# A change to a kernel

A Trainium2 kernel in raw Bass. Each change is traced through the code before it is run; then its result is given, and at the end why.

## The inputs

From the reference program:

~~~python
kernel_name = 'mk_metaformer_d1_conv_nchw256_r2_8085ef'
_drawn_inputs = setup_inputs
def setup_inputs(seed: int=0):
    np.random.seed(seed)
    _w = jnp.asarray
    def _rec_inputs():
        import jax
        import jax.numpy as jnp
        _gk = jax.random.key(seed)
        x = -0.0005153 + 1.001 * jax.random.normal(jax.random.fold_in(_gk, 1), (4, 128, 56, 56), jnp.float32)
        return x
    x = _rec_inputs()
    def _L0_conv_setup():
        import jax, jax.numpy as jnp
        import numpy as np
        B, C, G, K, S, P, R = (4, 128, 16, 7, 1, 3, 4)
        H = W = 56
        key = jax.random.key(seed)
        k1, k2, k3 = jax.random.split(key, 3)
        x = jax.random.normal(k1, (B, C, H, W), jnp.float32)
        reduce_w = jax.random.normal(k2, (C // R, C), jnp.float32) * 0.05
        reduce_b = jnp.zeros((C // R,), jnp.float32)
        span_w = jax.random.normal(k3, (K * K * G, C // R), jnp.float32) * 0.05
        span_b = jnp.zeros((K * K * G,), jnp.float32)
        return {'x': x, 'reduce_w': reduce_w, 'reduce_b': reduce_b, 'span_w': span_w, 'span_b': span_b}
    _L0_conv_all = _L0_conv_setup()
    _L0_conv_in = {k: v for k, v in _L0_conv_all.items() if k in ('reduce_w', 'reduce_b', 'span_w', 'span_b')}
    del _L0_conv_all
    def _L0_ffn_setup():
        import jax, jax.numpy as jnp
        import numpy as np
        N_EXPERTS = 8
        TOP_K = 2
        key = jax.random.key(seed)
        ks = jax.random.split(key, 5)
        B, T, C, E, H = (8, 1024, 128, 8, 341)
        scale = 1.0 / np.sqrt(C)
        return {'x': jax.random.normal(ks[0], (B, T, C), dtype=jnp.float32), 'router_w': jax.random.normal(ks[1], (E, C), dtype=jnp.float32) * scale, 'w1': jax.random.normal(ks[2], (E, H, C), dtype=jnp.float32) * scale, 'w2': jax.random.normal(ks[3], (E, C, H), dtype=jnp.float32) * (1.0 / np.sqrt(H)), 'w3': jax.random.normal(ks[4], (E, H, C), dtype=jnp.float32) * scale}
    _L0_ffn_all = _L0_ffn_setup()
    _L0_ffn_in = {k: v for k, v in _L0_ffn_all.items() if k in ('router_w', 'w1', 'w2', 'w3')}
    del _L0_ffn_all
    return {'x': x, 'L0_conv_reduce_w': _L0_conv_in['reduce_w'], 'L0_conv_reduce_b': _L0_conv_in['reduce_b'], 'L0_conv_span_w': _L0_conv_in['span_w'], 'L0_conv_span_b': _L0_conv_in['span_b'], 'L0_ffn_router_w': _L0_ffn_in['router_w'], 'L0_ffn_w1': _L0_ffn_in['w1'], 'L0_ffn_w2': _L0_ffn_in['w2'], 'L0_ffn_w3': _L0_ffn_in['w3']}
def setup_inputs(seed=0):
    import zlib
    import numpy as np
    out = dict(_drawn_inputs(seed))
    spreads = {'L0_conv_reduce_b': (0.0, 0.1), 'L0_conv_span_b': (0.0, 0.1)}
    factors = {}
    for name, (base, spread) in spreads.items():
        noise = np.random.default_rng([zlib.crc32(name.encode()), seed]).standard_normal(out[name].shape)
        drawn = base * np.exp(spread * noise) if base else spread * noise
        out[name] = jnp.asarray(drawn.astype(out[name].dtype))
    for name, factor in factors.items():
        out[name] = (out[name] * factor).astype(out[name].dtype)
    return out
~~~

## The kernel

This version passes the check below. Parts that the changes do not touch are left out, as marked.

~~~python
from contextlib import ExitStack
import concourse.bass as bass
from concourse import mybir
F32 = mybir.dt.float32
F32R = mybir.dt.float32r
U32 = mybir.dt.uint32
ALU = mybir.AluOpType
ACT = mybir.ActivationFunctionType
AX = mybir.AxisListType.X
B, C, H, W = 4, 128, 56, 56
GROUPS, KS, PAD, RED = 16, 7, 3, 32
EXPERTS, HID = 8, 341
LN_C_EPS, LN_T_EPS, GATE_EPS = 1e-6, 1e-5, 1e-9
ROWS = 8
N = ROWS * W
SUBS, SUB = 4, N // 4
PER_IMG = H // ROWS
TILES = B * PER_IMG
PW = W + 2 * PAD
IMG = (H + 2 * PAD) * PW
CPE = 3
HC = -(-HID // CPE)
CH = EXPERTS * CPE
PAIRS = [(dy * PW + dx, 1) for dy in range(KS) for dx in (0, 2, 4)] + [(dy * PW + 6, PW) for dy in (0, 2, 4)]
SINGLE = 6 * PW + 6
TAPS = len(PAIRS) + 1
TAP_ORDER = [(dy * KS + dx + i) for dy in range(KS) for dx in (0, 2, 4) for i in (0, 1)] + [
    (dy + i) * KS + 6 for dy in (0, 2, 4) for i in (0, 1)] + [KS * KS - 1]
BY_VECTOR = (1, 6, 11, 16, 19, 22)
BY_POOL = [u for u in range(TAPS - 1) if u not in BY_VECTOR]
V_SUMS = len(BY_VECTOR) - 1
PRING = 5
POOL_OPS = len(BY_POOL) - 1 + 2
GW = 72
STEPS = CH
UNITS_AT = {s: [] for s in range(STEPS)}
_u = 0
for _s in range(1, STEPS):
    for _ in range(2 if _s in (9, 17) else 1):
        UNITS_AT[_s].append(_u)
        _u += 1
assert _u == TAPS
LAG = 2
BANK_AT = {s: [] for s in range(STEPS)}
BANK_AT[0].append(("conv", "h"))
BANK_AT[1].append(("ffn", "gates_t"))
BANK_AT[4].append(("ln2", "x1_t"))
BANK_AT[5].append(("ln1", "x_t"))
BANK_AT[11].append(("ln2", "xn2"))
BANK_AT[12].append(("ln2", "logits"))
BANK_AT[14].append(("ln1", "xn"))
for _e in range(EXPERTS):
    BANK_AT[CPE * _e + 2].append(("ffn", f"gate{_e}"))
AHEAD = {"ln1": 4, "conv": 2, "ln2": 1, "ffn": 0, "tail": -1}
def bodies():
    out = []
    for t in range(-4, TILES + 1):
        stages = tuple(s for s, a in AHEAD.items() if 0 <= t + a < TILES)
        first = t == 0 or t + AHEAD["conv"] == 0 or t + AHEAD["ln2"] == 0 or t + AHEAD["ln1"] == 0
        if out and out[-1][2] == stages and not out[-1][3] and not first:
            out[-1][1] = t + 1
        else:
            out.append([t, t + 1, stages, first])
    return [(a, b, s) for a, b, s, _ in out]
def bank_uses(stages):
    return [name for s in range(STEPS) for stage, name in BANK_AT[s] if stage in stages]
def build(nc, x, w_red, b_red, w_span, router, w1, w3, w2, ident, select, iota, out):
    with ExitStack() as ctx:
        def sb(name, shape, dt=F32):
            return ctx.enter_context(nc.sbuf_tensor(name, shape, dt))
        def psum(name, shape):
            return ctx.enter_context(nc.psum_tensor(name, shape, F32))
        def sem(name):
            return ctx.enter_context(nc.semaphore(name))
        kern_ps = psum("kern_ps", [C, 2, 2, 512])
        h1_ps = psum("h1_ps", [C, 512])
        h3_ps = psum("h3_ps", [C, 512])
        y_ps = psum("y_ps", [C, 512])
        bank = psum("bank", [C, 512])
        w1_hi, w1_lo = sb("w1_hi", [C, CH * HC], F32R), sb("w1_lo", [C, CH * HC], F32R)
        w3_hi, w3_lo = sb("w3_hi", [C, CH * HC], F32R), sb("w3_lo", [C, CH * HC], F32R)
        w2_sb = sb("w2_sb", [HC, CH, C])
        span = sb("span", [98, KS * KS * C], F32R)
        red_sb = sb("red_sb", [C, 3 * RED])
        bred_sb = sb("bred_sb", [3 * RED, 1])
# ... lines 86 to 90 left out
        minus_half = sb("minus_half", [SUB, SUBS])
        euler = sb("euler", [SUB, SUBS * EXPERTS])
        xn = sb("xn", [C, 2 * IMG])
        x_ln = sb("x_ln", [C, N])
        x_res = sb("x_res", [C, N])
        h_stack = sb("h_stack", [98, N], F32R)
        h_full = sb("h_full", [2 * RED, N])
        prod = sb("prod", [C, PRING, 2 * N])
        prod_v = sb("prod_v", [C, 2 * N])
        acc_p = sb("acc_p", [C, 2 * N])
        acc_v = sb("acc_v", [C, 2 * N])
        single = sb("single", [C, N])
        tok = {k: sb(f"tok_{k}", [SUB, SUBS, C]) for k in ("ln1", "ln2")}
        stats = {k: sb(f"stats_{k}", [SUB, SUBS, 6]) for k in ("ln1", "ln2")}
        mv = {k: sb(f"mv_{k}", [SUB, SUBS, 2]) for k in ("ln1", "ln2")}
        veps = {k: sb(f"veps_{k}", [SUB, SUBS]) for k in ("ln1", "ln2")}
        rstd = {k: sb(f"rstd_{k}", [SUB, SUBS]) for k in ("ln1", "ln2")}
        shift = {k: sb(f"shift_{k}", [SUB, SUBS]) for k in ("ln1", "ln2")}
        logits = sb("logits", [SUB, SUBS, EXPERTS])
        lmax = sb("lmax", [SUB, SUBS])
# ... lines 111 to 126 left out
        nothing = sb("nothing", [1, 1])
        x1 = sb("x1", [C, N])
        x1_p = sb("x1_p", [C, N])
        x1_res = sb("x1_res", [C, N])
        xn2 = sb("xn2", [C, N])
        xf_hi, xf_lo = sb("xf_hi", [C, N], F32R), sb("xf_lo", [C, N], F32R)
        silu = sb("silu", [HC, 2, N])
        hid = sb("hid", [HC, 3, N])
        gate_b = sb("gate_b", [C, 2, N])
        gy = sb("gy", [C, 2, N])
        y_acc = sb("y_acc", [C, N])
        y_out = sb("y_out", [C, N])
        s_const = sem("s_const")
        s_w2_in = sem("s_w2_in")
        s_stage = [sem(f"s_stage{i}") for i in range(PRING)]
        s_piece_hi = sem("s_piece_hi")
# ... lines 143 to 146 left out
        s_bank = sem("s_bank")
        s_bank_out = sem("s_bank_out")
        s_x_ln = sem("s_x_ln")
        s_x_res = sem("s_x_res")
        s_ln = {k: sem(f"s_{k}_v") for k in ("ln1", "ln2")}
        s_rstd = {k: sem(f"s_{k}_rstd") for k in ("ln1", "ln2")}
        s_tok = {k: sem(f"s_{k}_tok") for k in ("ln1", "ln2")}
        s_h_lo = sem("s_h_lo")
        s_kern = sem("s_kern")
# ... lines 156 to 162 left out
        s_gate_lo = sem("s_gate_lo")
        s_xf_hi = sem("s_xf_hi")
        s_xf_lo = sem("s_xf_lo")
        s_h1 = sem("s_h1")
        s_silu = sem("s_silu")
        s_h3 = sem("s_h3")
        s_hid = sem("s_hid")
        s_w2 = sem("s_w2")
        s_gy = sem("s_gy")
        s_y = sem("s_y")
        s_out = sem("s_out")
        RT = 17
        NCONST = 6
        span_pieces = [("span", i) for i in range(KS)]
        w_pieces = [(w, i) for w in ("w1", "w3") for i in range(4)]
        PIECES = span_pieces + w_pieces
        WCOLS = CH * HC // 4
        SCOLS = KS * C
        def w_pieces_in(t):
            if isinstance(t, int) and t in (-4, -3):
                n = len(w_pieces) // 2
                return range(len(span_pieces) + (t + 4) * n, len(span_pieces) + (t + 5) * n)
            return range(0)
        def after(eng, s, per, tile, k):
            v = tile * per + k
            if not isinstance(v, int) or v > 0:
                eng.wait_ge(s, v)
        def after_apart(s, per, tile, k):
            after(nc.vector, s, per, tile, k)
            nc.vector.memset(nothing[:], 0.0)
        def run(eng, body):
            base = 0
            for first, end, stages in bodies():
# ... lines 196 to 201 left out
                base += uses * (end - first)
        def bank_count(stages, base, name):
            return base + bank_uses(stages).index(name) + 1
        def xn_at(tile):
            return ((tile // PER_IMG) % 2) * IMG + (tile % PER_IMG) * (ROWS * PW)
        def window(start, pair_step=None):
            pdim = list(xn[:, 0:1].ap[0])
            dims = ([[pair_step, 2]] if pair_step else []) + [[PW, ROWS], [1, W]]
            return bass.AP(tensor=xn[:, 0:1].tensor, offset=start, ap=[pdim] + dims)
        def rows(ap):
            return ap.rearrange("p (r w) -> p r w", w=W)
        def pair_rows(ap):
            return ap.rearrange("p (i r w) -> p i r w", i=2, w=W)
        block = ctx.enter_context(nc.Block())
        @block.sync
        def _(sp):
# ... lines 218 to 229 left out
            for i in range(len(span_pieces)):
                load_piece(i)
            def body(t, stages, base):
                if "ln1" in stages:
                    after(sp, s_tok["ln1"], 1, t + AHEAD["ln1"], 0)
                    sp.dma_start(x_ln[:], x[:, bass.ds((t + AHEAD["ln1"]) * N, N)]).then_inc(s_x_ln, 16)
                for i in w_pieces_in(t):
                    load_piece(i)
                if isinstance(t, int) and t == -3:
                    sp.dma_start(w2_sb[:].rearrange("p a b -> p (a b)"), w2).then_inc(s_w2_in, 16)
                if "conv" in stages:
                    after(sp, s_accp, POOL_OPS, t + AHEAD["conv"], 0)
                    sp.dma_start(x_res[:], x[:, bass.ds((t + AHEAD["conv"]) * N, N)]).then_inc(s_x_res, 16)
                if "tail" in stages:
                    after(sp, s_y, EXPERTS, t - 1, EXPERTS)
# ... lines 245 to 248 left out
        def _(pe):
            mm = nc.tensor.matmul
            def body(t, stages, base):
                f, c = t, t + AHEAD["conv"]
                used = [0]
                def take_bank():
                    v = base + used[0]
                    if not isinstance(v, int) or v > 0:
                        pe.wait_ge(s_bank_out, v)
                    used[0] += 1
                def bank_use(stage, name):
                    take_bank()
                    if name == "h":
                        i = mm(bank[0:3 * RED, 0:N], red_sb[:], window(xn_at(c) + PAD * PW + PAD), start=True, stop=True)
                    elif name in ("x_t", "x1_t"):
                        if name == "x_t":
                            after(pe, s_x_ln, 16, t + AHEAD["ln1"], 16)
                        else:
                            after(pe, s_x1, 3, t + AHEAD["ln2"], 3)
                        src = x_ln if name == "x_t" else x1
                        for k in range(SUBS):
                            i = nc.tensor.transpose(bank[0:SUB, k * C:(k + 1) * C], src[:, k * SUB:(k + 1) * SUB], ident_sb[:])
                    elif name in ("xn", "xn2"):
                        after(pe, s_tok[stage], 1, t + AHEAD[stage], 1)
                        for k in range(SUBS):
                            i = nc.tensor.transpose(bank[:, k * SUB:(k + 1) * SUB], tok[stage][:, k, :], ident_sb[0:SUB, 0:SUB])
                    elif name == "logits":
                        for k in range(SUBS):
                            i = mm(bank[0:SUB, k * EXPERTS:(k + 1) * EXPERTS], xn2[:, k * SUB:(k + 1) * SUB], router_sb[:],
                                   start=True, stop=True)
                    elif name == "gates_t":
                        after(pe, s_rt, RT, f, RT)
                        for k in range(SUBS):
                            i = nc.tensor.transpose(bank[0:GW, k * SUB:(k + 1) * SUB], gates[:, k, :], ident_sb[0:SUB, 0:SUB])
                    else:
                        e = int(name[4:])
                        if e == 0:
                            after(pe, s_gate_lo, 1, f, 1)
                        i = mm(bank[:, 0:N], select_sb[:, e * C:(e + 1) * C], gate_t[:], start=True, stop=True)
                    i.then_inc(s_bank, 1)
                def unit(u):
                    if u == 0:
                        after(pe, s_h_lo, 1, c, 1)
                        after(pe, s_prod, TAPS, c, 0)
                    elif u >= 2:
                        after(pe, s_prod, TAPS, c, u - 1)
                    for i in range(2 if u < TAPS - 1 else 1):
                        k = 2 * u + i
                        last = mm(kern_ps[:, u % 2, i, 0:N], span[:, k * C:(k + 1) * C], h_stack[:], start=True, stop=True)
                    last.then_inc(s_kern, 1)
                def hidden(j, ps, hi, lo, done):
                    a, b = j * HC, (j + 1) * HC
                    mm(ps[0:HC, 0:N], hi[:, a:b], xf_hi[:], start=True, stop=False)
                    mm(ps[0:HC, 0:N], hi[:, a:b], xf_lo[:], start=False, stop=False)
                    mm(ps[0:HC, 0:N], lo[:, a:b], xf_hi[:], start=False, stop=True).then_inc(done, 1)
                def down(tile, j):
                    after(pe, s_hid, CH, tile, j + 1)
                    if j % CPE == 0:
                        after(pe, s_gy, EXPERTS, tile, j // CPE)
                    mm(y_ps[:, 0:N], w2_sb[:, j, :], hid[:, j % 3, :], start=j % CPE == 0,
                       stop=j % CPE == CPE - 1).then_inc(s_w2, 1)
                if isinstance(t, int) and t == 0:
                    pe.wait_ge(s_piece_lo, len(PIECES))
                    pe.wait_ge(s_w2_in, 16)
                for j in range(STEPS):
                    if j == 0 and "conv" in stages:
                        bank_use("conv", "h")
                    if j == 0 and "tail" in stages:
                        down(f - 1, CH - LAG)
                    if "ffn" in stages:
                        if j == 0:
                            after(pe, s_xf_lo, 1, f, 1)
                        after(pe, s_silu, CH, f, j)
                        hidden(j, h1_ps, w1_hi, w1_lo, s_h1)
                    if "conv" in stages:
                        for u in UNITS_AT[j]:
                            unit(u)
                    if j == 1 and "tail" in stages:
                        down(f - 1, CH - 1)
                    if j >= LAG and "ffn" in stages:
                        down(f, j - LAG)
                    if "ffn" in stages:
                        after(pe, s_hid, CH, f, j)
                        hidden(j, h3_ps, w3_hi, w3_lo, s_h3)
                    for stage, name in BANK_AT[j]:
                        if stage in stages and name != "h":
                            bank_use(stage, name)
            pe.wait_ge(s_const, 16 * NCONST)
            pe.wait_ge(s_sel, 1)
            pe.wait_ge(s_set, 2)
            pe.wait_ge(s_setp, 2)
            pe.wait_ge(s_piece_lo, len(span_pieces))
            run(pe, body)
        @block.scalar
        def _(act):
            act_f = nc.scalar.activation
            def high_parts(i):
                kind, k = PIECES[i]
                act.wait_ge(s_stage[i % PRING], 16 * (i // PRING + 1))
                if kind == "span":
                    act_f(span[:, k * SCOLS:(k + 1) * SCOLS], prod[0:98, i % PRING, 0:SCOLS], ACT.Copy).then_inc(s_piece_hi, 1)
                else:
                    dst = (w1_hi if kind == "w1" else w3_hi)[:, k * WCOLS:(k + 1) * WCOLS]
                    act_f(dst, prod[:, i % PRING, 0:WCOLS], ACT.Copy).then_inc(s_piece_hi, 1)
            for i in range(len(span_pieces)):
                high_parts(i)
            act.wait_ge(s_const, 16 * NCONST)
            act_f(select_sb[:], select_raw[:], ACT.Copy).then_inc(s_sel, 1)
            act.wait_ge(s_setp, 2)
            def body(t, stages, base):
                f, c = t, t + AHEAD["conv"]
                used = [0]
                def bank_use(stage, name):
                    used[0] += 1
                    act.wait_ge(s_bank, base + used[0])
                    if name == "h":
                        act_f(h_full[RED:2 * RED, :], bank[RED:2 * RED, 0:N], ACT.Identity, bias=bred_sb[RED:2 * RED, 0:1])
                        i = act_f(h_stack[0:3 * RED, :], bank[0:3 * RED, 0:N], ACT.Identity, bias=bred_sb[:, 0:1])
                    elif name in ("x_t", "x1_t"):
                        i = act_f(tok[stage][:], bank[0:SUB, :].rearrange("p (a b) -> p a b", a=SUBS), ACT.Copy)
                    elif name == "xn":
                        dst = window(xn_at(t + AHEAD["ln1"]) + PAD * PW + PAD)
                        i = act_f(dst, rows(bank[:, 0:N]), ACT.Copy)
                    elif name == "xn2":
                        after(act, s_xf_lo, 1, t + AHEAD["ln2"], 0)
                        i = act_f(xn2[:], bank[:, 0:N], ACT.Copy)
                    elif name == "logits":
                        i = act_f(logits[:], bank[0:SUB, 0:SUBS * EXPERTS].rearrange("p (a b) -> p a b", a=SUBS), ACT.Copy)
                    elif name == "gates_t":
                        act_f(gate_f[:], bank[0:40, 0:N], ACT.Copy)
                        i = act_f(gate_t[:], bank[0:40, 0:N], ACT.Copy)
                    else:
                        e = int(name[4:])
                        after(act, s_gy, EXPERTS, f, e - 1)
                        i = act_f(gate_b[:, e % 2, :], bank[:, 0:N], ACT.Copy)
                    i.then_inc(s_bank_out, 1)
                def normalise(stage, tile):
                    after(act, s_ln[stage], 4, tile, 4)
                    for k in range(SUBS):
                        i = act_f(tok[stage][:, k, :], tok[stage][:, k, :], ACT.Identity,
                                  bias=shift[stage][:, k:k + 1], scale=rstd[stage][:, k:k + 1])
                    i.then_inc(s_tok[stage], 1)
                for j in range(STEPS):
                    if j == 0 and "ffn" in stages:
                        after(act, s_h3, CH, f, 0)
                        act_f(xf_hi[:], xn2[:], ACT.Copy).then_inc(s_xf_hi, 1)
                    if j == 0 and "conv" in stages:
                        bank_use("conv", "h")
                    if "ffn" in stages:
                        after(act, s_h1, CH, f, j + 1)
                        after(act, s_hid, CH, f, j - 1)
                        act_f(silu[:, j % 2, :], h1_ps[0:HC, 0:N], ACT.Silu).then_inc(s_silu, 1)
                    for stage, name in BANK_AT[j]:
                        if stage in stages and name != "h":
                            bank_use(stage, name)
                    if j == 6:
                        for i in w_pieces_in(t):
                            high_parts(i)
                    if j == 9 and "ln2" in stages:
                        normalise("ln2", t + AHEAD["ln2"])
                    if j == 11 and "ln1" in stages:
                        normalise("ln1", t + AHEAD["ln1"])
                    if j == STEPS - 1 and "ln2" in stages:
                        after(act, s_y, EXPERTS, t, 1)
                        act_f(x1_res[:], x1[:], ACT.Copy).then_inc(s_x1_res, 1)
            run(act, body)
        @block.vector
        def _(dve):
            v = nc.vector
            v.memset(h_stack[96:98, :].bitcast(F32), 1.0).then_inc(s_set, 1)
            v.memset(gates[:], 0.0).then_inc(s_set, 1)
            def low_parts(i):
# ... lines 421 to 423 left out
                if kind == "span":
                    hi = span[64:97, k * SCOLS:(k + 1) * SCOLS]
                    v.tensor_tensor(hi, prod[64:97, i % PRING, 0:SCOLS], hi.bitcast(F32), ALU.subtract).then_inc(s_piece_lo, 1)
                else:
                    hi, lo = (w1_hi, w1_lo) if kind == "w1" else (w3_hi, w3_lo)
                    v.tensor_tensor(lo[:, k * WCOLS:(k + 1) * WCOLS], prod[:, i % PRING, 0:WCOLS],
                                    hi[:, k * WCOLS:(k + 1) * WCOLS].bitcast(F32), ALU.subtract).then_inc(s_piece_lo, 1)
            for i in range(len(span_pieces)):
                low_parts(i)
# ... lines 433 to 435 left out
            def body(t, stages, base):
                f, c, l = t, t + AHEAD["conv"], t + AHEAD["ln2"]
                def ln(stage, k, name, eps):
                    tile = t + AHEAD[stage]
                    if k == 0:
                        dve.wait_ge(s_bank_out, bank_count(stages, base, name))
                        for q in range(SUBS):
                            i = v.bn_stats(stats[stage][:, q, :], tok[stage][:, q, :])
                    elif k == 1:
                        after_apart(s_ln[stage], 4, tile, 1)
                        for q in range(SUBS):
                            i = v.bn_aggr(mv[stage][:, q, :], stats[stage][:, q, :])
                    elif k == 2:
                        after(dve, s_ln[stage], 4, tile, 2)
                        i = v.tensor_scalar(veps[stage][:], mv[stage][:, :, 1], eps, None, ALU.add)
                    else:
                        after(dve, s_rstd[stage], 1, tile, 1)
                        i = v.scalar_tensor_tensor(out=shift[stage][:], in0=mv[stage][:, :, 0], scalar=-1.0,
                                                   in1=rstd[stage][:], op0=ALU.mult, op1=ALU.mult)
                    i.then_inc(s_ln[stage], 1)
                def router_step(k):
                    if k == 0:
                        dve.wait_ge(s_bank_out, bank_count(stages, base, "logits"))
                        i = v.tensor_reduce(lmax[:], logits[:], AX, ALU.max)
                    elif k == 2:
                        after(dve, s_exp, SUBS, l, SUBS)
                        i = v.tensor_reduce(lsum[:], lexp[:], AX, ALU.add)
                    else:
                        if k in (5, 6):
                            after_apart(s_rt, RT, l, k)
                        else:
                            after(dve, s_rt, RT, l, k)
                    if k == 1:
                        i = v.tensor_tensor(ldiff[:], logits[:], lmax[:].unsqueeze(2).broadcast_to([SUB, SUBS, EXPERTS]), ALU.subtract)
                    elif k == 3:
                        i = v.reciprocal(rsum[:], lsum[:])
                    elif k == 4:
                        i = v.tensor_tensor(probs[:], lexp[:], rsum[:].unsqueeze(2).broadcast_to([SUB, SUBS, EXPERTS]), ALU.mult)
                    elif k == 5:
                        for q in range(SUBS):
                            i = v.max(top[:, q, :], probs[:, q, :])
                    elif k == 6:
                        for q in range(SUBS):
                            i = v.max_index(top_at[:, q, :], top[:, q, :], probs[:, q, :])
                    elif k == 7:
                        i = v.tensor_copy(top_atf[:], top_at[:, :, 0:2])
                    elif k == 8:
                        i = v.tensor_tensor(gden[:], top[:, :, 0], top[:, :, 1], ALU.add)
                    elif k == 9:
                        i = v.tensor_scalar(gden[:], gden[:], GATE_EPS, None, ALU.add)
                    elif k == 10:
                        i = v.reciprocal(grec[:], gden[:])
                    elif k == 11:
                        i = v.tensor_tensor(gtop[:], top[:, :, 0:2], grec[:].unsqueeze(2).broadcast_to([SUB, SUBS, 2]), ALU.mult)
                    elif k in (12, 13):
                        i = v.tensor_tensor((hot0, hot1)[k - 12][:], iota_sb[:],
                                            top_atf[:, :, k - 12:k - 11].broadcast_to([SUB, SUBS, EXPERTS]), ALU.is_equal)
                    elif k in (14, 15):
                        hot = (hot0, hot1)[k - 14]
                        i = v.tensor_tensor(hot[:], hot[:], gtop[:, :, k - 14:k - 13].broadcast_to([SUB, SUBS, EXPERTS]), ALU.mult)
                    elif k == 16:
                        v.tensor_tensor(gates[:, :, 0:EXPERTS], hot0[:], hot1[:], ALU.add)
                        i = v.tensor_tensor(gates[:, :, 32:32 + EXPERTS], hot0[:], hot1[:], ALU.add)
                    i.then_inc(s_rt, 1)
                def unit(u):
                    after(dve, s_kern, TAPS, c, u + 1)
                    start = xn_at(c)
                    if u in BY_VECTOR:
                        k = BY_VECTOR.index(u)
                        dst = prod_v if k else acc_v
                        if k:
                            after(dve, s_accv, V_SUMS, c, k - 1)
                        else:
                            after(dve, s_x1, 3, c - 1, 1)
                        dst = dst[:]
                    else:
                        k = BY_POOL.index(u) if u < TAPS - 1 else len(BY_POOL)
                        if k >= PRING:
                            after(dve, s_accp, POOL_OPS, c, max(k - PRING, 1))
                        else:
                            after(dve, s_accp, POOL_OPS, c - 1, max(i for i in range(len(BY_POOL) + 1) if i % PRING == k))
                        dst = prod[:, k % PRING, :]
                    if u == TAPS - 1:
                        v.tensor_tensor(rows(dst[:, 0:N]), rows(kern_ps[:, u % 2, 0, 0:N]),
                                        window(start + SINGLE), ALU.mult).then_inc(s_prod, 1)
                        return
                    v.tensor_tensor(pair_rows(dst), kern_ps[:, u % 2, :, 0:N].rearrange("p i (r w) -> p i r w", w=W),
                                    window(start + PAIRS[u][0], PAIRS[u][1]), ALU.mult).then_inc(s_prod, 1)
                def own_sum(u):
                    after(dve, s_prod, TAPS, c, u + 1)
                    after(dve, s_accv, V_SUMS, c, BY_VECTOR.index(u) - 1)
                    v.tensor_tensor(acc_v[:], acc_v[:], prod_v[:], ALU.add).then_inc(s_accv, 1)
                def sum_x1(k):
                    if k == 0:
                        after(dve, s_accv, V_SUMS, l, V_SUMS)
                        after(dve, s_x1_res, 1, l, 0)
                        i = v.tensor_tensor(x1[:], acc_v[:, 0:N], acc_v[:, N:2 * N], ALU.add)
                    else:
                        after(dve, s_accp, POOL_OPS, l, POOL_OPS)
                        after(dve, s_x1, 3, l, k)
                        i = v.tensor_tensor(x1[:], x1[:], (single, x1_p)[k - 1][:], ALU.add)
                    i.then_inc(s_x1, 1)
                def gated(tile, e):
                    after(dve, s_w2, CH, tile, CPE * (e + 1))
                    after(dve, s_y, EXPERTS, tile, e - 1)
                    v.tensor_tensor(gy[:, e % 2, :], y_ps[:, 0:N], gate_b[:, e % 2, :], ALU.mult).then_inc(s_gy, 1)
                for j in range(STEPS):
                    if j == 0 and "ffn" in stages:
                        after(dve, s_xf_hi, 1, f, 1)
                        v.tensor_tensor(xf_lo[:], xn2[:], xf_hi[:].bitcast(F32), ALU.subtract).then_inc(s_xf_lo, 1)
                    if j == 0 and "conv" in stages:
                        dve.wait_ge(s_bank_out, bank_count(stages, base, "h"))
                        v.tensor_tensor(h_stack[RED:2 * RED, :], h_full[RED:2 * RED, :],
                                        h_stack[RED:2 * RED, :].bitcast(F32), ALU.subtract).then_inc(s_h_lo, 1)
                    if j == 1 and "ln2" in stages:
                        sum_x1(0)
                    if "conv" in stages:
                        for u in UNITS_AT[j]:
                            unit(u)
                    if j == 1 and "tail" in stages:
                        dve.wait_ge(s_bank_out, base)
                        gated(f - 1, EXPERTS - 1)
                    if j >= 4 and (j - 4) % CPE == 0 and "ffn" in stages:
                        e = (j - 4) // CPE
                        dve.wait_ge(s_bank_out, bank_count(stages, base, f"gate{e}"))
                        gated(f, e)
                    if "ln2" in stages:
                        if j == 3:
                            sum_x1(1)
                            sum_x1(2)
                        if j == 5:
                            ln("ln2", 0, "x1_t", LN_T_EPS)
                        if j == 6:
                            ln("ln2", 1, "x1_t", LN_T_EPS)
                        if j == 9:
                            ln("ln2", 3, "x1_t", LN_T_EPS)
                        if j in (13, 14):
                            router_step(j - 13)
                    if "ffn" in stages:
                        after(dve, s_silu, CH, f, j + 1)
                        after(dve, s_h3, CH, f, j + 1)
                        after(dve, s_w2, CH, f, j - 2)
                        v.tensor_tensor(hid[:, j % 3, :], silu[:, j % 2, :], h3_ps[0:HC, 0:N], ALU.mult).then_inc(s_hid, 1)
                    if "conv" in stages:
                        for u in UNITS_AT[j]:
                            if u in BY_VECTOR[1:]:
                                own_sum(u)
                    if j == 6 and "ln2" in stages:
                        ln("ln2", 2, "x1_t", LN_T_EPS)
                    if "ln1" in stages:
                        if j in (6, 7, 8):
                            ln("ln1", j - 6, "x_t", LN_C_EPS)
                        if j == 11:
                            ln("ln1", 3, "x_t", LN_C_EPS)
                    if j == 9:
                        for i in w_pieces_in(t):
                            low_parts(i)
                    if "ln2" in stages and j >= 18:
                        for k in range(2 + 3 * (j - 18), min(2 + 3 * (j - 17), RT)):
                            router_step(k)
                    if j == 1 and "ffn" in stages:
                        dve.wait_ge(s_bank_out, bank_count(stages, base, "gates_t"))
                        v.tensor_tensor(gate_t[32:40, :], gate_f[32:40, :], gate_t[32:40, :].bitcast(F32),
                                        ALU.subtract).then_inc(s_gate_lo, 1)
            run(dve, body)
        @block.gpsimd
        def _(pool):
# ... lines 603 to 608 left out
            def body(t, stages, base):
                f, c, l = t, t + AHEAD["conv"], t + AHEAD["ln2"]
                def rsqrt(stage):
                    after(pool, s_ln[stage], 4, t + AHEAD[stage], 3)
                    after(pool, s_tok[stage], 1, t + AHEAD[stage], 0)
                    g.tensor_tensor(rstd[stage][:], veps[stage][:], minus_half[:], ALU.pow).then_inc(s_rstd[stage], 1)
                def unit(u):
                    if u in BY_POOL[1:]:
                        after(pool, s_prod, TAPS, c, u + 1)
                        k = BY_POOL.index(u)
                        if k == 1:
                            after(pool, s_accp, POOL_OPS, c, 0)
                            g.tensor_tensor(acc_p[:], prod[:, 0, :], prod[:, 1, :], ALU.add).then_inc(s_accp, 1)
                        else:
                            after(pool, s_accp, POOL_OPS, c, k - 1)
                            g.tensor_tensor(acc_p[:], acc_p[:], prod[:, k % PRING, :], ALU.add).then_inc(s_accp, 1)
                    elif u == TAPS - 1:
                        after(pool, s_prod, TAPS, c, TAPS)
                        after(pool, s_x_res, 16, c, 16)
                        after(pool, s_x1, 3, c - 1, 3)
                        g.tensor_tensor(single[:], x_res[:], prod[:, len(BY_POOL) % PRING, 0:N], ALU.add).then_inc(s_accp, 1)
                        after(pool, s_accp, POOL_OPS, c, POOL_OPS - 2)
                        g.tensor_tensor(x1_p[:], acc_p[:, 0:N], acc_p[:, N:2 * N], ALU.add).then_inc(s_accp, 1)
                def exponentials(q):
                    after(pool, s_rt, RT, l, 2)
                    g.tensor_tensor(lexp[:, q, :], euler[:, 0:EXPERTS], ldiff[:, q, :], ALU.pow).then_inc(s_exp, 1)
                def add_expert(tile, e):
                    after(pool, s_gy, EXPERTS, tile, e + 1)
                    after(pool, s_y, EXPERTS, tile, e)
                    if e == 0:
                        after(pool, s_x1_res, 1, tile, 1)
                        i = g.tensor_tensor(y_acc[:], x1_res[:], gy[:, 0, :], ALU.add)
                    elif e < EXPERTS - 1:
                        i = g.tensor_tensor(y_acc[:], y_acc[:], gy[:, e % 2, :], ALU.add)
                    else:
                        after(pool, s_out, 16, tile, 0)
                        i = g.tensor_tensor(y_out[:], y_acc[:], gy[:, e % 2, :], ALU.add)
                    i.then_inc(s_y, 1)
                for j in range(STEPS):
                    if j == 1 and "tail" in stages:
                        add_expert(f - 1, EXPERTS - 1)
                    if j >= 4 and (j - 4) % CPE == 0 and "ffn" in stages:
                        add_expert(f, (j - 4) // CPE)
                    if j == 7 and "ln2" in stages:
                        rsqrt("ln2")
                    if j == 9 and "ln1" in stages:
                        rsqrt("ln1")
                    if "conv" in stages:
                        for u in UNITS_AT[j]:
                            unit(u)
                    if j in (14, 15) and "ln2" in stages:
                        exponentials(2 * (j - 14))
                        exponentials(2 * (j - 14) + 1)
            run(pool, body)
def kernel(x, L0_conv_reduce_w, L0_conv_reduce_b, L0_conv_span_w, L0_conv_span_b, L0_ffn_router_w,
           L0_ffn_w1, L0_ffn_w2, L0_ffn_w3):
    import numpy as np
    import concourse.bacc as bacc
    from concourse.bass_utils import run_bass_kernel_spmd
# ... lines 668 to 670 left out
    w_red = np.ascontiguousarray(np.tile(np.asarray(L0_conv_reduce_w).T, (1, 3)))
    b_red = np.ascontiguousarray(np.tile(np.asarray(L0_conv_reduce_b), 3).reshape(3 * RED, 1))
# ... lines 673 to 688 left out
    arrays = {
# ... lines 690 to 692 left out
        "iota": np.ascontiguousarray(np.broadcast_to(np.tile(np.arange(EXPERTS, dtype=f), SUBS), (SUB, SUBS * EXPERTS))),
    }
    nc = bacc.Bacc("TRN2", target_bir_lowering=False, num_devices=1)
    args = [nc.dram_tensor(f"in_{n}", a.shape, mybir.dt.from_np(a.dtype), kind="ExternalInput").ap() for n, a in arrays.items()]
    out = nc.dram_tensor("out", (C, B * H * W), F32, kind="ExternalOutput").ap()
# ... lines 698 to 702 left out
~~~

## The check

Each version is built for the chip and then run in the instruction-level simulator with its race detector on. The run must end, and the outputs must be finite and agree with the reference within bounds. A version can fail by a data race, a semaphore race, a deadlock, NaN or inf, wrong values, a read of memory that it has not written, or a refusal by the build. The simulator fills memory that was never written with NaN and refuses most reads of bytes that still belong to an earlier tile.

## Change 1, to the kernel above

~~~diff
--- before.py
+++ after.py
@@ -30,6 +30,7 @@
 BY_POOL = [u for u in range(TAPS - 1) if u not in BY_VECTOR]
 V_SUMS = len(BY_VECTOR) - 1
 PRING = 5
+HR = 3
 POOL_OPS = len(BY_POOL) - 1 + 2
 GW = 72
 STEPS = CH
@@ -40,23 +41,23 @@
         UNITS_AT[_s].append(_u)
         _u += 1
 assert _u == TAPS
-LAG = 2
+LAG = 3
 BANK_AT = {s: [] for s in range(STEPS)}
-BANK_AT[0].append(("conv", "h"))
 BANK_AT[1].append(("ffn", "gates_t"))
-BANK_AT[4].append(("ln2", "x1_t"))
-BANK_AT[5].append(("ln1", "x_t"))
+BANK_AT[5].append(("ln2", "x1_t"))
+BANK_AT[7].append(("ln1", "x_t"))
 BANK_AT[11].append(("ln2", "xn2"))
-BANK_AT[12].append(("ln2", "logits"))
+BANK_AT[13].append(("ln2", "logits"))
 BANK_AT[14].append(("ln1", "xn"))
+BANK_AT[22].append(("reduce", "h"))
 for _e in range(EXPERTS):
-    BANK_AT[CPE * _e + 2].append(("ffn", f"gate{_e}"))
-AHEAD = {"ln1": 4, "conv": 2, "ln2": 1, "ffn": 0, "tail": -1}
+    BANK_AT[min(CPE * _e + 3, STEPS - 1)].append(("ffn", f"gate{_e}"))
+AHEAD = {"ln1": 4, "reduce": 3, "conv": 2, "ln2": 1, "ffn": 0, "tail": -1}
 def bodies():
     out = []
     for t in range(-4, TILES + 1):
         stages = tuple(s for s, a in AHEAD.items() if 0 <= t + a < TILES)
-        first = t == 0 or t + AHEAD["conv"] == 0 or t + AHEAD["ln2"] == 0 or t + AHEAD["ln1"] == 0
+        first = any(t + a == 0 for a in AHEAD.values())
         if out and out[-1][2] == stages and not out[-1][3] and not first:
             out[-1][1] = t + 1
         else:
@@ -94,7 +95,7 @@
         x_ln = sb("x_ln", [C, N])
         x_res = sb("x_res", [C, N])
         h_stack = sb("h_stack", [98, N], F32R)
-        h_full = sb("h_full", [2 * RED, N])
+        h_full = sb("h_full", [3 * RED, N])
         prod = sb("prod", [C, PRING, 2 * N])
         prod_v = sb("prod_v", [C, 2 * N])
         acc_p = sb("acc_p", [C, 2 * N])
@@ -130,9 +131,11 @@
         x1_res = sb("x1_res", [C, N])
         xn2 = sb("xn2", [C, N])
         xf_hi, xf_lo = sb("xf_hi", [C, N], F32R), sb("xf_lo", [C, N], F32R)
-        silu = sb("silu", [HC, 2, N])
-        hid = sb("hid", [HC, 3, N])
+        silu = sb("silu", [HC, HR, N])
+        h3_sb = sb("h3_sb", [HC, HR, N])
+        hid = sb("hid", [HC, HR, N])
         gate_b = sb("gate_b", [C, 2, N])
+        y_sb = sb("y_sb", [C, 2, N])
         gy = sb("gy", [C, 2, N])
         y_acc = sb("y_acc", [C, N])
         y_out = sb("y_out", [C, N])
@@ -166,8 +169,11 @@
         s_h1 = sem("s_h1")
         s_silu = sem("s_silu")
         s_h3 = sem("s_h3")
+        s_h3_out = sem("s_h3_out")
+        s_h_hi = sem("s_h_hi")
         s_hid = sem("s_hid")
         s_w2 = sem("s_w2")
+        s_y_out = sem("s_y_out")
         s_gy = sem("s_gy")
         s_y = sem("s_y")
         s_out = sem("s_out")
@@ -259,7 +265,7 @@
                 def bank_use(stage, name):
                     take_bank()
                     if name == "h":
-                        i = mm(bank[0:3 * RED, 0:N], red_sb[:], window(xn_at(c) + PAD * PW + PAD), start=True, stop=True)
+                        i = mm(bank[0:3 * RED, 0:N], red_sb[:], window(xn_at(t + AHEAD["reduce"]) + PAD * PW + PAD), start=True, stop=True)
                     elif name in ("x_t", "x1_t"):
                         if name == "x_t":
                             after(pe, s_x_ln, 16, t + AHEAD["ln1"], 16)
@@ -298,40 +304,38 @@
                     last.then_inc(s_kern, 1)
                 def hidden(j, ps, hi, lo, done):
                     a, b = j * HC, (j + 1) * HC
-                    mm(ps[0:HC, 0:N], hi[:, a:b], xf_hi[:], start=True, stop=False)
-                    mm(ps[0:HC, 0:N], hi[:, a:b], xf_lo[:], start=False, stop=False)
-                    mm(ps[0:HC, 0:N], lo[:, a:b], xf_hi[:], start=False, stop=True).then_inc(done, 1)
+                    if j == 0:
+                        after(pe, s_xf_hi, 1, f, 1)
+                    mm(ps[0:HC, 0:N], lo[:, a:b], xf_hi[:], start=True, stop=False)
+                    mm(ps[0:HC, 0:N], hi[:, a:b], xf_hi[:], start=False, stop=False)
+                    if j == 0:
+                        after(pe, s_xf_lo, 1, f, 1)
+                    mm(ps[0:HC, 0:N], hi[:, a:b], xf_lo[:], start=False, stop=True).then_inc(done, 1)
                 def down(tile, j):
                     after(pe, s_hid, CH, tile, j + 1)
                     if j % CPE == 0:
-                        after(pe, s_gy, EXPERTS, tile, j // CPE)
-                    mm(y_ps[:, 0:N], w2_sb[:, j, :], hid[:, j % 3, :], start=j % CPE == 0,
+                        after(pe, s_y_out, EXPERTS, tile, j // CPE)
+                    mm(y_ps[:, 0:N], w2_sb[:, j, :], hid[:, j % HR, :], start=j % CPE == 0,
                        stop=j % CPE == CPE - 1).then_inc(s_w2, 1)
                 if isinstance(t, int) and t == 0:
                     pe.wait_ge(s_piece_lo, len(PIECES))
                     pe.wait_ge(s_w2_in, 16)
                 for j in range(STEPS):
-                    if j == 0 and "conv" in stages:
-                        bank_use("conv", "h")
-                    if j == 0 and "tail" in stages:
-                        down(f - 1, CH - LAG)
+                    if j < LAG and "tail" in stages:
+                        down(f - 1, CH - LAG + j)
                     if "ffn" in stages:
-                        if j == 0:
-                            after(pe, s_xf_lo, 1, f, 1)
                         after(pe, s_silu, CH, f, j)
                         hidden(j, h1_ps, w1_hi, w1_lo, s_h1)
                     if "conv" in stages:
                         for u in UNITS_AT[j]:
                             unit(u)
-                    if j == 1 and "tail" in stages:
-                        down(f - 1, CH - 1)
                     if j >= LAG and "ffn" in stages:
                         down(f, j - LAG)
                     if "ffn" in stages:
-                        after(pe, s_hid, CH, f, j)
+                        after(pe, s_h3_out, CH, f, j)
                         hidden(j, h3_ps, w3_hi, w3_lo, s_h3)
                     for stage, name in BANK_AT[j]:
-                        if stage in stages and name != "h":
+                        if stage in stages:
                             bank_use(stage, name)
             pe.wait_ge(s_const, 16 * NCONST)
             pe.wait_ge(s_sel, 1)
@@ -362,8 +366,8 @@
                     used[0] += 1
                     act.wait_ge(s_bank, base + used[0])
                     if name == "h":
-                        act_f(h_full[RED:2 * RED, :], bank[RED:2 * RED, 0:N], ACT.Identity, bias=bred_sb[RED:2 * RED, 0:1])
-                        i = act_f(h_stack[0:3 * RED, :], bank[0:3 * RED, 0:N], ACT.Identity, bias=bred_sb[:, 0:1])
+                        after(act, s_h_lo, 1, t + AHEAD["reduce"], 0)
+                        i = act_f(h_full[:], bank[0:3 * RED, 0:N], ACT.Identity, bias=bred_sb[:, 0:1])
                     elif name in ("x_t", "x1_t"):
                         i = act_f(tok[stage][:], bank[0:SUB, :].rearrange("p (a b) -> p a b", a=SUBS), ACT.Copy)
                     elif name == "xn":
@@ -382,6 +386,10 @@
                         after(act, s_gy, EXPERTS, f, e - 1)
                         i = act_f(gate_b[:, e % 2, :], bank[:, 0:N], ACT.Copy)
                     i.then_inc(s_bank_out, 1)
+                def copy_y(tile, e):
+                    after(act, s_w2, CH, tile, CPE * (e + 1))
+                    after(act, s_gy, EXPERTS, tile, e - 1)
+                    act_f(y_sb[:, e % 2, :], y_ps[:, 0:N], ACT.Copy).then_inc(s_y_out, 1)
                 def normalise(stage, tile):
                     after(act, s_ln[stage], 4, tile, 4)
                     for k in range(SUBS):
@@ -393,20 +401,28 @@
                         after(act, s_h3, CH, f, 0)
                         act_f(xf_hi[:], xn2[:], ACT.Copy).then_inc(s_xf_hi, 1)
                     if j == 0 and "conv" in stages:
-                        bank_use("conv", "h")
+                        after(act, s_kern, TAPS, c, 0)
+                        act_f(h_stack[0:3 * RED, :], h_full[:], ACT.Copy).then_inc(s_h_hi, 1)
                     if "ffn" in stages:
                         after(act, s_h1, CH, f, j + 1)
-                        after(act, s_hid, CH, f, j - 1)
-                        act_f(silu[:, j % 2, :], h1_ps[0:HC, 0:N], ACT.Silu).then_inc(s_silu, 1)
+                        after(act, s_hid, CH, f, j + 1 - HR)
+                        act_f(silu[:, j % HR, :], h1_ps[0:HC, 0:N], ACT.Silu).then_inc(s_silu, 1)
+                    if j < LAG and j == LAG - 1 and "tail" in stages:
+                        copy_y(f - 1, EXPERTS - 1)
+                    if j >= LAG and (j - LAG) % CPE == CPE - 1 and "ffn" in stages:
+                        copy_y(f, (j - LAG) // CPE)
+                    if "ffn" in stages:
+                        after(act, s_h3, CH, f, j + 1)
+                        act_f(h3_sb[:, j % HR, :], h3_ps[0:HC, 0:N], ACT.Copy).then_inc(s_h3_out, 1)
                     for stage, name in BANK_AT[j]:
-                        if stage in stages and name != "h":
+                        if stage in stages:
                             bank_use(stage, name)
                     if j == 6:
                         for i in w_pieces_in(t):
                             high_parts(i)
                     if j == 9 and "ln2" in stages:
                         normalise("ln2", t + AHEAD["ln2"])
-                    if j == 11 and "ln1" in stages:
+                    if j == 12 and "ln1" in stages:
                         normalise("ln1", t + AHEAD["ln1"])
                     if j == STEPS - 1 and "ln2" in stages:
                         after(act, s_y, EXPERTS, t, 1)
@@ -536,56 +552,60 @@
                         i = v.tensor_tensor(x1[:], x1[:], (single, x1_p)[k - 1][:], ALU.add)
                     i.then_inc(s_x1, 1)
                 def gated(tile, e):
-                    after(dve, s_w2, CH, tile, CPE * (e + 1))
+                    after(dve, s_y_out, EXPERTS, tile, e + 1)
                     after(dve, s_y, EXPERTS, tile, e - 1)
-                    v.tensor_tensor(gy[:, e % 2, :], y_ps[:, 0:N], gate_b[:, e % 2, :], ALU.mult).then_inc(s_gy, 1)
+                    v.tensor_tensor(gy[:, e % 2, :], y_sb[:, e % 2, :], gate_b[:, e % 2, :], ALU.mult).then_inc(s_gy, 1)
+                def hidden(tile, j):
+                    after(dve, s_silu, CH, tile, j + 1)
+                    after(dve, s_h3_out, CH, tile, j + 1)
+                    after(dve, s_w2, CH, tile, j + 1 - HR)
+                    v.tensor_tensor(hid[:, j % HR, :], silu[:, j % HR, :], h3_sb[:, j % HR, :], ALU.mult).then_inc(s_hid, 1)
                 for j in range(STEPS):
                     if j == 0 and "ffn" in stages:
                         after(dve, s_xf_hi, 1, f, 1)
                         v.tensor_tensor(xf_lo[:], xn2[:], xf_hi[:].bitcast(F32), ALU.subtract).then_inc(s_xf_lo, 1)
                     if j == 0 and "conv" in stages:
-                        dve.wait_ge(s_bank_out, bank_count(stages, base, "h"))
+                        after(dve, s_h_hi, 1, c, 1)
                         v.tensor_tensor(h_stack[RED:2 * RED, :], h_full[RED:2 * RED, :],
                                         h_stack[RED:2 * RED, :].bitcast(F32), ALU.subtract).then_inc(s_h_lo, 1)
+                    if j == 0 and "tail" in stages:
+                        hidden(f - 1, CH - 1)
+                    if j >= 1 and "ffn" in stages:
+                        hidden(f, j - 1)
                     if j == 1 and "ln2" in stages:
                         sum_x1(0)
                     if "conv" in stages:
                         for u in UNITS_AT[j]:
                             unit(u)
-                    if j == 1 and "tail" in stages:
+                    if j == LAG and "tail" in stages:
                         dve.wait_ge(s_bank_out, base)
                         gated(f - 1, EXPERTS - 1)
-                    if j >= 4 and (j - 4) % CPE == 0 and "ffn" in stages:
-                        e = (j - 4) // CPE
+                    if j > LAG and (j - LAG) % CPE == 0 and "ffn" in stages:
+                        e = (j - LAG) // CPE - 1
                         dve.wait_ge(s_bank_out, bank_count(stages, base, f"gate{e}"))
                         gated(f, e)
                     if "ln2" in stages:
                         if j == 3:
                             sum_x1(1)
                             sum_x1(2)
-                        if j == 5:
+                        if j == 6:
                             ln("ln2", 0, "x1_t", LN_T_EPS)
-                        if j == 6:
+                        if j == 7:
                             ln("ln2", 1, "x1_t", LN_T_EPS)
                         if j == 9:
                             ln("ln2", 3, "x1_t", LN_T_EPS)
-                        if j in (13, 14):
-                            router_step(j - 13)
-                    if "ffn" in stages:
-                        after(dve, s_silu, CH, f, j + 1)
-                        after(dve, s_h3, CH, f, j + 1)
-                        after(dve, s_w2, CH, f, j - 2)
-                        v.tensor_tensor(hid[:, j % 3, :], silu[:, j % 2, :], h3_ps[0:HC, 0:N], ALU.mult).then_inc(s_hid, 1)
+                        if j in (14, 15):
+                            router_step(j - 14)
                     if "conv" in stages:
                         for u in UNITS_AT[j]:
                             if u in BY_VECTOR[1:]:
                                 own_sum(u)
-                    if j == 6 and "ln2" in stages:
+                    if j == 7 and "ln2" in stages:
                         ln("ln2", 2, "x1_t", LN_T_EPS)
                     if "ln1" in stages:
-                        if j in (6, 7, 8):
-                            ln("ln1", j - 6, "x_t", LN_C_EPS)
-                        if j == 11:
+                        if j in (8, 9, 10):
+                            ln("ln1", j - 8, "x_t", LN_C_EPS)
+                        if j == 12:
                             ln("ln1", 3, "x_t", LN_C_EPS)
                     if j == 9:
                         for i in w_pieces_in(t):
@@ -645,20 +665,20 @@
                         i = g.tensor_tensor(y_out[:], y_acc[:], gy[:, e % 2, :], ALU.add)
                     i.then_inc(s_y, 1)
                 for j in range(STEPS):
-                    if j == 1 and "tail" in stages:
+                    if j == LAG + 1 and "tail" in stages:
                         add_expert(f - 1, EXPERTS - 1)
-                    if j >= 4 and (j - 4) % CPE == 0 and "ffn" in stages:
-                        add_expert(f, (j - 4) // CPE)
-                    if j == 7 and "ln2" in stages:
+                    if j > LAG + 1 and (j - LAG - 1) % CPE == 0 and "ffn" in stages:
+                        add_expert(f, (j - LAG - 1) // CPE - 1)
+                    if j == 8 and "ln2" in stages:
                         rsqrt("ln2")
-                    if j == 9 and "ln1" in stages:
+                    if j == 11 and "ln1" in stages:
                         rsqrt("ln1")
                     if "conv" in stages:
                         for u in UNITS_AT[j]:
                             unit(u)
-                    if j in (14, 15) and "ln2" in stages:
-                        exponentials(2 * (j - 14))
-                        exponentials(2 * (j - 14) + 1)
+                    if j in (15, 16) and "ln2" in stages:
+                        exponentials(2 * (j - 15))
+                        exponentials(2 * (j - 15) + 1)
             run(pool, body)
 def kernel(x, L0_conv_reduce_w, L0_conv_reduce_b, L0_conv_span_w, L0_conv_span_b, L0_ffn_router_w,
            L0_ffn_w1, L0_ffn_w2, L0_ffn_w3):
~~~

### Trace

**Step 1. The hunks in order.**
- `HR = 3` is a new ring depth.
- `LAG` goes from 2 to 3. `BANK_AT` moves: x1_t 5, x_t 7, logits 13, h 22 (now stage "reduce"), gate e at min(3e+3, 23). `AHEAD` gains reduce = 3, and `first` covers every stage.
- `h_full` grows to 96 partitions.
- `silu` grows to 3 slots. `h3_sb` and `y_sb` are new.
- Semaphores `s_h3_out`, `s_h_hi` and `s_y_out` are new.
- PE: h reads tile t+3, hidden is reordered, and down waits on `s_y_out`. The tail covers three downs, and h3 waits on `s_h3_out`.
- ACT: h goes only to `h_full`, and `h_stack` is copied from `h_full` at j = 0. `copy_y` and the h3 copy are added. ln1 normalise moves to 12.
- DVE: gated reads `y_sb`, hid runs one step late, and the gated, ln and router steps move.
- Pool: add_expert, rsqrt and exponentials move.

**Step 2. Bank order.** The uses fall at 1, 3, 5, 6, 7, 9, 11, 12, 13, 14, 15, 18, 21, 22, 23, with gate7 at 23 and no shared step. PE and ACT both walk `BANK_AT[j]`, and `bank_uses` gives the same order. Counts agree.

**Step 3. h reads xn.** In body t the h matmul at step 22 reads the centre rows of tile t+3, written by ACT in body t-1 at step 14. PE's `take_bank` waits for all earlier `s_bank_out`, so those bytes are there.

**Step 4. Does ACT see its own h_full?**
- Write, step 22: `act_f(h_full[:], bank[0:3 * RED, 0:N], ACT.Identity, ...)`, then `i.then_inc(s_bank_out, 1)`.
- Read, next body, step 0: `after(act, s_kern, TAPS, c, 0)`, then `act_f(h_stack[0:3 * RED, :], h_full[:], ACT.Copy)`.

Main loop: gate7 follows h at step 23. PE's take_bank waits until `s_bank_out` counts h, then raises `s_bank`, and ACT waits for that. The write is ordered through PE.

First trip: t = -3 has ln1 and reduce only, so the uses are x_t (7), xn (14), h (22). No gate follows. ACT does nothing at step 23 of that body. In body -2, c = 0, so `after` gets 25*0 + 0 = 0 and emits no wait. There is no ffn either, so the next printed ACT instruction after the write of `h_full` reads it, with nothing between.

Body -2 into -1: c = 1 and the wait is `s_kern` >= 25. PE's last unit at step 23 depends on `s_prod`, not on ACT's h copy. It still does not order the pair.

Does queue order close it? The Trainium skill's VectorE page says the drain does not make a same-engine read after write safe, and gives a ScalarE accumulator output used as the next op's `scale` as stale too. Its ScalarE page has back-to-back ACTIVATEs overlapping by about 93 ns. The Bass rules call same-engine waits often required. The printed kernel orders such pairs elsewhere: `after(dve, s_x1, 3, l, k)` in `sum_x1`, `after(pool, s_y, EXPERTS, tile, e)` in `add_expert`. The old ACT code read `bank` twice and so had no such pair. Parts of `run` are left out; nothing printed supplies the order.

**Step 5. The other h edges.** `after(act, s_h_lo, 1, t + AHEAD["reduce"], 0)` requires t+3 low parts, which includes tile t+2, so `h_full` is free before its rewrite. Rewriting `h_stack` waits for all of tile c-1's `s_kern`. DVE waits on `s_h_hi` before reading both buffers. PE unit 0 waits on `s_h_lo`.

**Step 6. The hid ring.** silu slot j%3 waits `s_hid` j-2, so product j-3 has been formed. The h3 copy comes after that wait on ACT, so `h3_sb` is covered as well. The write of `hid` waits `s_w2` j-2, so down j-3 is done. h3_ps reuse waits `s_h3_out` j. For j = 0 of tile 1 these values are 22 = 24-2, consistent with ring positions since 24 % 3 = 0.

**Step 7. Hidden sums.** xf_hi is waited before the first matmul and xf_lo before the third. The three products are the same, in another order. h3 at j = 0 follows on the same queue with both waits already met.

**Step 8. Expert schedule by hand.** Downs in the body cover j-3 = 0..20, so experts 0..6 are complete at step 23. `copy_y` runs at j = 5, 8, ..., 23 for e = 0..6, and the tail at j = 2 does e = 7. That is eight.

DVE: `if j > LAG and (j - LAG) % CPE == 0` holds at j = 6, 9, 12, 15, 18, 21, so e = 0..5. Expert 6 would need j = 24, and STEPS is 24. The tail does only `gated(f - 1, EXPERTS - 1)`. Expert 6 is never gated.

Pool: j = 7, 10, ..., 22 gives e = 0..5, and the tail at j = 4 does 7. Expert 6 is missing here too.

**Step 9. What follows from that.** For tile 0, `s_gy` reaches 6, and ACT's waits for gate7 and copy_y(7) need 6, which pass. In body 1, gated(0, 7) needs `s_y` >= 6, which Pool has given, and `s_gy` becomes 7. Pool's `add_expert(0, 7)` waits for `s_gy` >= 8. DVE goes on to gated(1, 0) at j = 6, which needs `s_y` >= 8 - 1 = 7, while `s_y` stays at 6. Each waits on the other: a certain hang in body 1 if the run gets there.

**Step 10. Remaining places.** `copy_y` and the h3 copy read PSUM on ACT after PE's semaphores; gated now reads only SBUF, so y_ps has one reader. y_sb slot reuse waits `s_gy` e-1, so product e-2 is formed. ln1 runs stats 8, aggr 9, veps 10, Pool rsqrt 11, shift and normalise 12, in producer order. Router 14, 15 and exponentials 15, 16 follow logits at 13. New SBUF is two buffers plus one extra silu slot, about 10 KiB a partition; the total cannot be formed here.

**Step 11. Weighing.** Two faults stand. The missing expert 6 hangs Pool and DVE in body 1 on every schedule. The unordered `h_full` write and read on ACT occur three bodies earlier, between bodies -3 and -2, and the missing edge does not depend on the schedule. With a race detector that judges an engine's overlapping instructions by semaphores, as the kernel's own self-waits suggest, that pair is met first. If the detector accepts ACT's queue order, the run reaches the hang instead. The forecast is a data race on `h_full`, with deadlock the close alternative.

Verdict before the run: it fails with a data race (chance of passing: 2 in 100).

### Result

The version failed with a data race.

~~~text
RaceCondition: Single-core race (core 0)
READ(h_full) without proper synchronization with prior op WRITE(h_full) which is Activation instruction #29, but this READ is only synchronized with Activation instructions through #28.
Prior Instruction I-3079 : ACT Activation wait:S[s_bank]>=5 out=[dt.float32@h_full_set:[[448, 96], [1, 448]]] in=[dt.float32@bank_set:[[512, 96], [1, 448]], dt.float32@bred_sb_set:[[1, 96], [1, 1]], 1, 0] func=ActivationFunctionType.Identity  update:S[s_bank_out]++1
Current Instruction I-3080 : ACT Activation out=[dt.float32r@h_stack_set:[[448, 96], [1, 448]]] in=[dt.float32@h_full_set:[[448, 96], [1, 448]], 0, 1, 0] func=ActivationFunctionType.Copy  update:S[s_h_hi]++1
~~~

## Trying a fix

Step 4 found this: I-3080 reads `h_full` after I-3079, Activation #29, but is synchronized only through #28. Its copy must wait for `s_bank_out` at `base`, which also covers DVE's `xn` reads. Steps 8 and 9 found expert 6 missing; the tail must gate and add it.

~~~diff
--- before.py
+++ after.py
@@ -402,4 +402,5 @@
                         act_f(xf_hi[:], xn2[:], ACT.Copy).then_inc(s_xf_hi, 1)
                     if j == 0 and "conv" in stages:
+                        act.wait_ge(s_bank_out, base)
                         after(act, s_kern, TAPS, c, 0)
                         act_f(h_stack[0:3 * RED, :], h_full[:], ACT.Copy).then_inc(s_h_hi, 1)
@@ -578,7 +579,7 @@
                         for u in UNITS_AT[j]:
                             unit(u)
-                    if j == LAG and "tail" in stages:
+                    if j in (0, LAG) and "tail" in stages:
                         dve.wait_ge(s_bank_out, base)
-                        gated(f - 1, EXPERTS - 1)
+                        gated(f - 1, EXPERTS - 2 + j // LAG)
                     if j > LAG and (j - LAG) % CPE == 0 and "ffn" in stages:
                         e = (j - LAG) // CPE - 1
@@ -666,6 +667,6 @@
                     i.then_inc(s_y, 1)
                 for j in range(STEPS):
-                    if j == LAG + 1 and "tail" in stages:
-                        add_expert(f - 1, EXPERTS - 1)
+                    if j in (1, LAG + 1) and "tail" in stages:
+                        add_expert(f - 1, EXPERTS - 2 + j // (LAG + 1))
                     if j > LAG + 1 and (j - LAG - 1) % CPE == 0 and "ffn" in stages:
                         add_expert(f, (j - LAG - 1) // CPE - 1)
~~~

At each body start `base` counts every earlier bank copy, including h, so ACT's read follows its write. The tail now gates experts 6 and 7 at steps 0 and 3, and Pool adds them at 1 and 4, giving eight counts per tile. Gate 0's wait for `s_gy` at 8f - 1 is met by expert 6. No buffer grows. The remaining risk is another unordered pair among the moved stages or in left-out lines; a pass is likely. Chance of passing: 85 in 100.

The patched version passed the check.

The run confirms the three hunks together; none was tested alone, so it does not show the hang of steps 8 and 9 by itself, and the patched version was not run on a chip. The patch cures the ordering and restores expert 6 while keeping the new pipeline. It gives up a possible overlap: in the main loop `base` also counts gate7, so the `h_stack` copy waits for that ACT copy too.

## Why change 1 failed

The deciding rule comes from the message: ACT's queue order does not count as synchronization. Before the change only DVE read `h_full`, after its wait on `s_bank_out` for h.

Harm on a chip is not settled. The Trainium skill's VectorE page measures stale same-engine reads for VectorE pairs and a ScalarE accumulator output used as `scale`; its ScalarE page measures overlapping ACTIVATEs. The run shows what the check refuses, not what a chip would have read here.

The trace in hindsight. The forecast was right, and step 4 decided it. The result settles step 11's doubt whether the detector accepts ACT's queue order; it does not.

Step 4 stops at bodies -2 and -1, but body -1 also has no gate after h, so the pair is unordered into body 0 as well. `base` covers that place too.

Step 6, "these values are 22 = 24-2", follows a list that includes `s_h3_out`: that wait at j = 0 of tile 1 is 24. Only `s_hid` and `s_w2` wait for 22.

Steps 8 and 9 recount correctly: gated and add_expert reach e = 0..5 and 7, never 6. That hang was never run. Step 4 noted the left-out part of `run`; the message confirms that nothing there orders the pair.

To carry over. When a change makes an engine read a buffer that the same engine wrote, look for semaphore waits that put the read after that write's completion, directly or through another engine, above all in the prologue bodies where `after` emits no wait and later stages are absent. When a pipeline lag grows, count that every expert index is still served.
